# FFN input transpose moved from TensorE to a DRAM regroup plus VectorE 32×32 block transposes

A Trainium2 kernel in raw Bass, reviewed for correctness before it was run.

## The reference

~~~python
import numpy as np
import jax
import jax.numpy as jnp
def _softmax(x, axis=-1):
    return jax.nn.softmax(x, axis=axis)
def _gelu(x):
    return jax.nn.gelu(x, approximate=True)
def _silu(x):
    return jax.nn.silu(x)
def _sigmoid(x):
    return jax.nn.sigmoid(x)
def _layernorm(x, axis=-1, eps=1e-05):
    m = jnp.mean(x, axis=axis, keepdims=True)
    v = jnp.var(x, axis=axis, keepdims=True)
    return (x - m) / jnp.sqrt(v + eps)
def _scatter_add(tgt, idx, src, axis=0):
    return tgt.at[idx].add(src)
def _segment_sum(src, seg, n):
    return jax.ops.segment_sum(src, seg, n)
kernel_name = 'mk_flamingo_gated_d1_seqx_r2_535196'
def setup_inputs(seed: int=0):
    np.random.seed(seed)
    _w = jnp.asarray
    def _rec_inputs():
        import jax
        import jax.numpy as jnp
        _rk = jax.random.key(seed)
        x = -0.0002928 + 1 * jax.random.normal(jax.random.fold_in(_rk, 1), (16, 512, 512), jnp.float32)
        _lenS = 512 - jax.random.randint(jax.random.fold_in(_rk, 7), (16,), 0, max(1, 512 // 4) + 1, jnp.int32)
        _lenS2 = 77 - jax.random.randint(jax.random.fold_in(_rk, 8), (16,), 0, max(1, 77 // 4) + 1, jnp.int32)
        _ctx_1024P = jax.random.normal(jax.random.fold_in(_rk, 11), (16, 16, 512), jnp.float32)
        _ctx_1024c = jax.random.dirichlet(jax.random.fold_in(_rk, 511), 0.3 * jnp.ones((16,), jnp.float32), (16, 77))
        _ctx_1024t = jnp.einsum('bsk,bkd->bsd', _ctx_1024c, _ctx_1024P)
        _ctx_1024t = _ctx_1024t * jax.lax.rsqrt(jnp.mean(jnp.square(_ctx_1024t)) + 1e-12) * 0.953939
        ctx_1024 = -1.39393e-06 + 0.999914 * (_ctx_1024t + 0.3 * jax.random.normal(jax.random.fold_in(_rk, 611), (16, 77, 512), jnp.float32))
        _g = jax.random.normal(jax.random.fold_in(_rk, 9001), (2, 1), jnp.float32)
        _g = jnp.sign(_g) * jnp.maximum(jnp.abs(_g), 1.0) + (_g == 0) * 1.0
        g_xattn = _g[0]
        g_ffn = _g[1]
        return (x, ctx_1024, g_xattn, g_ffn)
    x, ctx_1024, g_xattn, g_ffn = _rec_inputs()
    def _L0_xattn_setup():
        import jax, jax.numpy as jnp
        import numpy as np
        DIM = 512
        N_HEADS = 16
        HEAD_DIM = DIM // N_HEADS
        B, N, M = (2, 1024, 1024)
        key = jax.random.key(seed)
        ks = jax.random.split(key, 10)
        s = 1.0 / np.sqrt(DIM)
        return {'x1': jax.random.normal(ks[0], (B, N, DIM), dtype=jnp.float32), 'x2': jax.random.normal(ks[1], (B, M, DIM), dtype=jnp.float32), 'Wq': jax.random.normal(ks[2], (DIM, DIM), dtype=jnp.float32) * s, 'bq': jnp.zeros((DIM,), dtype=jnp.float32), 'Wk': jax.random.normal(ks[3], (DIM, DIM), dtype=jnp.float32) * s, 'bk': jnp.zeros((DIM,), dtype=jnp.float32), 'Wv': jax.random.normal(ks[4], (DIM, DIM), dtype=jnp.float32) * s, 'bv': jnp.zeros((DIM,), dtype=jnp.float32), 'Wo': jax.random.normal(ks[5], (DIM, DIM), dtype=jnp.float32) * s, 'bo': jnp.zeros((DIM,), dtype=jnp.float32)}
    _L0_xattn_all = _L0_xattn_setup()
    _L0_xattn_in = {k: v for k, v in _L0_xattn_all.items() if k in ('Wq', 'bq', 'Wk', 'bk', 'Wv', 'bv', 'Wo', 'bo')}
    del _L0_xattn_all
    def _L0_ffn_setup():
        import jax, jax.numpy as jnp
        import numpy as np
        B, S, D_MODEL, D_FF = (4, 1024, 512, 2048)
        def _quantum_transform(hidden, theta, w_real, w_imag):
            imag = w_imag * jnp.sin(theta + hidden * 0.1)
            quantum_phase = jnp.cos(theta) * w_real + jnp.sin(theta) * w_imag
            return hidden + quantum_phase * imag * 0.1
        key = jax.random.key(seed)
        ks = jax.random.split(key, 8)
        return {'x': jax.random.normal(ks[0], (B, S, D_MODEL), dtype=jnp.float32), 'W1': jax.random.normal(ks[1], (D_MODEL, D_FF), dtype=jnp.float32) * (1.0 / np.sqrt(D_MODEL)), 'b1': jnp.zeros((D_FF,), dtype=jnp.float32), 'quantum_phases': jax.random.normal(ks[2], (D_FF,), dtype=jnp.float32) * (2.0 * np.pi), 'quantum_weights_real': jax.random.normal(ks[3], (D_FF,), dtype=jnp.float32) * 0.1, 'quantum_weights_imag': jax.random.normal(ks[4], (D_FF,), dtype=jnp.float32) * 0.1, 'W2': jax.random.normal(ks[5], (D_FF, D_MODEL), dtype=jnp.float32) * (1.0 / np.sqrt(D_FF)), 'b2': jnp.zeros((D_MODEL,), dtype=jnp.float32)}
    _L0_ffn_all = _L0_ffn_setup()
    _L0_ffn_in = {k: v for k, v in _L0_ffn_all.items() if k in ('W1', 'b1', 'quantum_phases', 'quantum_weights_real', 'quantum_weights_imag', 'W2', 'b2')}
    del _L0_ffn_all
    return {'x': x, 'ctx_1024': ctx_1024, 'g_xattn': g_xattn, 'g_ffn': g_ffn, 'L0_xattn_Wq': _L0_xattn_in['Wq'], 'L0_xattn_bq': _L0_xattn_in['bq'], 'L0_xattn_Wk': _L0_xattn_in['Wk'], 'L0_xattn_bk': _L0_xattn_in['bk'], 'L0_xattn_Wv': _L0_xattn_in['Wv'], 'L0_xattn_bv': _L0_xattn_in['bv'], 'L0_xattn_Wo': _L0_xattn_in['Wo'], 'L0_xattn_bo': _L0_xattn_in['bo'], 'L0_ffn_W1': _L0_ffn_in['W1'], 'L0_ffn_b1': _L0_ffn_in['b1'], 'L0_ffn_quantum_phases': _L0_ffn_in['quantum_phases'], 'L0_ffn_quantum_weights_real': _L0_ffn_in['quantum_weights_real'], 'L0_ffn_quantum_weights_imag': _L0_ffn_in['quantum_weights_imag'], 'L0_ffn_W2': _L0_ffn_in['W2'], 'L0_ffn_b2': _L0_ffn_in['b2']}
def reference(x, ctx_1024, g_xattn, g_ffn, L0_xattn_Wq, L0_xattn_bq, L0_xattn_Wk, L0_xattn_bk, L0_xattn_Wv, L0_xattn_bv, L0_xattn_Wo, L0_xattn_bo, L0_ffn_W1, L0_ffn_b1, L0_ffn_quantum_phases, L0_ffn_quantum_weights_real, L0_ffn_quantum_weights_imag, L0_ffn_W2, L0_ffn_b2):
    import jax
    import jax.numpy as jnp
    def _L0_xattn_ref(x1, x2, Wq, bq, Wk, bk, Wv, bv, Wo, bo):
        import jax, jax.numpy as jnp
        import numpy as np
        DIM = 512
        N_HEADS = 16
        HEAD_DIM = DIM // N_HEADS
        B, N, M = (2, 1024, 1024)
        b, n, _ = x1.shape
        m = x2.shape[1]
        q = x1 @ Wq.T + bq
        k = x2 @ Wk.T + bk
        v = x2 @ Wv.T + bv
        q = q.reshape(b, n, N_HEADS, HEAD_DIM).transpose(0, 2, 1, 3)
        k = k.reshape(b, m, N_HEADS, HEAD_DIM).transpose(0, 2, 1, 3)
        v = v.reshape(b, m, N_HEADS, HEAD_DIM).transpose(0, 2, 1, 3)
        scale = 1.0 / jnp.sqrt(jnp.asarray(HEAD_DIM, dtype=q.dtype))
        scores = jnp.einsum('bhnd,bhmd->bhnm', q, k) * scale
        attn = jax.nn.softmax(scores, axis=-1)
        o = jnp.einsum('bhnm,bhmd->bhnd', attn, v)
        o = o.transpose(0, 2, 1, 3).reshape(b, n, DIM)
        return o @ Wo.T + bo
    def _L0_ffn_ref(x, W1, b1, quantum_phases, quantum_weights_real, quantum_weights_imag, W2, b2):
        import jax, jax.numpy as jnp
        import numpy as np
        B, S, D_MODEL, D_FF = (4, 1024, 512, 2048)
        def _quantum_transform(hidden, theta, w_real, w_imag):
            imag = w_imag * jnp.sin(theta + hidden * 0.1)
            quantum_phase = jnp.cos(theta) * w_real + jnp.sin(theta) * w_imag
            return hidden + quantum_phase * imag * 0.1
        hidden = jnp.einsum('bsd,df->bsf', x, W1) + b1
        q = _quantum_transform(hidden, quantum_phases, quantum_weights_real, quantum_weights_imag)
        act = jax.nn.relu(q)
        return jnp.einsum('bsf,fd->bsd', act, W2) + b2
    x = x + jnp.tanh(g_xattn[0]) * _L0_xattn_ref(_layernorm(x, axis=-1), ctx_1024, L0_xattn_Wq, L0_xattn_bq, L0_xattn_Wk, L0_xattn_bk, L0_xattn_Wv, L0_xattn_bv, L0_xattn_Wo, L0_xattn_bo)
    x = x + jnp.tanh(g_ffn[0]) * _L0_ffn_ref(_layernorm(x, axis=-1), L0_ffn_W1, L0_ffn_b1, L0_ffn_quantum_phases, L0_ffn_quantum_weights_real, L0_ffn_quantum_weights_imag, L0_ffn_W2, L0_ffn_b2)
    return x
_drawn_inputs = setup_inputs
def setup_inputs(seed=0):
    import zlib
    import numpy as np
    out = dict(_drawn_inputs(seed))
    spreads = {'L0_xattn_bq': (0.0, 0.499),
     'L0_xattn_bk': (0.0, 2.0),
     'L0_xattn_bv': (0.0, 0.1),
     'L0_xattn_bo': (0.0, 0.1),
     'L0_ffn_b1': (0.0, 0.1),
     'L0_ffn_b2': (0.0, 0.1)}
    factors = {'L0_ffn_quantum_phases': 8.0,
     'L0_ffn_quantum_weights_real': 41.783,
     'L0_ffn_quantum_weights_imag': 8.0}
    for name, (base, spread) in spreads.items():
        noise = np.random.default_rng([zlib.crc32(name.encode()), seed]).standard_normal(out[name].shape)
        drawn = base * np.exp(spread * noise) if base else spread * noise
        out[name] = jnp.asarray(drawn.astype(out[name].dtype))
    for name, factor in factors.items():
        out[name] = (out[name] * factor).astype(out[name].dtype)
    return out
~~~

## The kernel before

This version passed the check below.

Parts that the change does not touch are left out, as marked.

~~~python
from contextlib import ExitStack
import concourse.bass as bass
from concourse import mybir
F32 = mybir.dt.float32
F32R = mybir.dt.float32r
ALU = mybir.AluOpType
ACT = mybir.ActivationFunctionType
AX_X = mybir.AxisListType.X
P = 128
HEADS = 16
EPS = 1e-5
TWO_PI = 6.283185307179586
TWO_PI_PARTS = (6.28125, 0.00193405151367187500, TWO_PI - 6.28125 - 0.00193405151367187500)
TWO_PI_BELOW = 6.2831850051879883
ROUND_MAGIC = 12582912.0
PASSES = ((0, 0), (0, 1), (1, 0))
def matmul3(pe, out, stationary, moving, first, last):
    for n, (s, m) in enumerate(PASSES):
        mm = pe.matmul(out, stationary(s), moving(m), start=first and n == 0,
                       stop=last and n == len(PASSES) - 1)
    return mm
class Count:
    def __init__(self, done, parity):
        self.done, self.parity, self.uses = done, parity % 2, 0
    def next(self):
        self.uses += 1
        return self.done + self.uses, (self.parity + self.uses - 1) % 2
class Slot:
    pass
def gated_attention_ffn_kernel(nc, x, ctx_in, g_xattn, g_ffn, wq, bq, wk, bk, wv, bv, wo, bo,
                               w1, b1, phases, w_real, w_imag, w2, b2, out):
    B, N, D = x.shape
    M = ctx_in.shape[1]
    F = w1.shape[1]
    DH = D // HEADS
    KT = D // P
    NT = N // P
    FT = F // P
    G = D // P
    HG = P // DH
    GC = HG * M
    PC = -(-2 * GC // P)
    NC = -(-GC // P)
    FROM = (0, GC - (NC - 1) * P)
    HALF = NT // 2
    UR = HALF * HG
    CB = 4
    ROUNDS = B // CB
    ROWS = CB * M
    RT = -(-ROWS // P)
    HT = 2
    CHUNK = HT * D
    CHUNKS = 2 * FT // HT
    STAGED = 3
    SCALE = float(DH) ** -0.5
    NVEC = 4 * FT + 2 * G
    assert N == 512 and D == 512 and G == KT == NT == 4 and B % CB == 0 and NC == 3 and PC == 5 and FT == 16
    x1 = nc.dram_tensor("x1_scratch", [B, N, D], F32).ap()
    k_parts = nc.dram_tensor("k_scratch", [B, G, P, 2, M], F32).ap()
    v_parts = nc.dram_tensor("v_scratch", [B * M, 2, D], F32).ap()
    ctx_rows = ctx_in.rearrange("b m d -> (b m) d")
    x_tiles = x.rearrange("b (t p) d -> b p t d", p=P)
    x1_tiles = x1.rearrange("b (t p) d -> b p t d", p=P)
    x1_rows = x1.rearrange("b (t p) d -> (b t) p d", p=P)
    out_rows = out.rearrange("b (t p) d -> (b t) p d", p=P)
    with ExitStack() as whole:
        def sb(stack, name, shape, dt=F32):
            return stack.enter_context(nc.sbuf_tensor(name, shape, dt))
        def sem(stack, name):
            return stack.enter_context(nc.semaphore(name))
        pair_bank = [whole.enter_context(nc.psum_tensor(f"pair_bank{i}", [P, 2, 512], F32)) for i in range(2)]
        t_bank = [whole.enter_context(nc.psum_tensor(f"t_bank{i}", [P, 512], F32)) for i in range(2)]
        m_bank = [whole.enter_context(nc.psum_tensor(f"m_bank{i}", [P, 512], F32)) for i in range(2)]
        ident = sb(whole, "ident", [P, P])
        minus_half = sb(whole, "minus_half", [P, NT])
        tanh_g = sb(whole, "tanh_g", [P, 2])
# ... lines 77 to 84 left out
        sine_gain = sb(whole, "sine_gain", [P, FT])
        x_in = sb(whole, "x_in", [P, NT, D])
        stats = sb(whole, "stats", [P, NT, 6])
        moments = sb(whole, "moments", [P, 3, NT])
# ... lines 89 to 99 left out
        def sums(dve, n, tiles=range(NT)):
            dve.wait_ge(x_loaded, 16 * n)
            for tile in tiles:
                dve.bn_stats(stats[:, tile, :], x_in[:, tile, :]).then_inc(stats_ready, 1)
        def statistics(dve, n):
            dve.wait_ge(stats_ready, NT * n)
# ... lines 106 to 119 left out
        def normalise(dve, n):
            dve.wait_ge(rstd_ready, n)
            for tile in range(NT):
                dve.tensor_scalar(x_in[:, tile, :], x_in[:, tile, :], mean[:, tile:tile + 1],
                                  rstd[:, tile:tile + 1], ALU.subtract, ALU.mult).then_inc(normed, 1)
        residual = [sb(whole, f"residual{t}", [P, D]) for t in range(NT)]
        x1_stored = [sem(whole, f"x1_stored{t}") for t in range(NT)]
# ... lines 127 to 163 left out
        PIECES = len(pieces[0])
# ... lines 165 to 174 left out
        def setup():
            with ExitStack() as st:
# ... lines 177 to 211 left out
                WV_AT, WQ_AT = (VECTORS_AT + 1 + KT * i for i in range(2))
                def ctx_at(r):
                    return 1 + KT * 3 + KT * r
                X_AT = ctx_at(ROUNDS)
                WO_AT = X_AT + KT
# ... lines 217 to 224 left out
                def _(sp):
# ... lines 226 to 247 left out
                    load_weight(1, wv)
                    sp.dma_start(x_in[:, :, :], x_tiles[0]).then_inc(x_loaded, 16)
                    load_weight(2, wq)
                    sp.dma_start(bv_rows[:, :], bv.rearrange("(a d) -> a d", a=1).to_broadcast([P, D]))\
                      .then_inc(bv_loaded, 16)
                    load_weight(3, wo)
                    sp.wait_ge(t_full, CTX0_AT + KT)
                    load_context(1)
                    store_keys(0)
                    store_values(0)
                    with sp.Fori(1, ROUNDS - 1) as r:
                        sp.wait_ge(t_full, ctx_at(r) + KT)
                        load_context(r + 1)
                        store_keys(r)
                        store_values(r)
                    store_keys(ROUNDS - 1)
                    sp.wait_ge(t_full, X_AT + KT)
                    sp.dma_start(x_in[:, :, :], x_tiles[1]).then_inc(x_loaded, 16)
                    store_values(ROUNDS - 1)
                    for stored in k_stored + v_stored:
                        sp.wait_ge(stored, 16 * ROUNDS)
                @block.gpsimd
                def _(pool):
                    pool.memset(minus_half[:, :], -0.5)
                    pool.memset(ident[:, :], 0.0).then_inc(zeroed, 1)
                    pool.wait_ge(zeroed, 1)
                    pool.affine_select(out=ident[:, :], in_=ident[:, :], compare_op=ALU.not_equal, fill=1.0,
# ... lines 275 to 287 left out
                def _(pe):
                    def transpose_weight(i, at):
                        for kt in range(KT):
# ... lines 291 to 295 left out
                            if t > 3:
                                pe.wait_ge(t_split, t - 3)
                            for ot in range(KT):
                                tr = pe.transpose(s_bank[t % 4][:, ot * P:(ot + 1) * P],
                                                  w_raw[i][:, ot, kt * P:(kt + 1) * P], ident[:, :])
                            tr.then_inc(t_full, 1)
                    def transpose_context(r, at):
                        pe.wait_ge(ctx_loaded, 16 * RT * (r + 1))
                        for kt in range(KT):
                            pe.wait_ge(t_split, at + kt - 3)
                            for j in range(RT):
                                n = v_rows(j)
                                tr = pe.transpose(ctx_bank(at, kt)[:, P * j:P * j + n],
                                                  ctx_raw[0:n, j, kt * P:(kt + 1) * P], ident[0:n, 0:n])
                            tr.then_inc(t_full, 1)
                    def keys(r, at):
                        for g in range(G):
                            if not (isinstance(r, int) and r == 0 and g < 2):
                                pe.wait_ge(proj_split, G * r + g - 1)
                            for kt in range(KT):
                                if g == 0:
                                    pe.wait_ge(t_split, at + kt + 1)
                                mm = matmul3(pe, m_bank[g % 2][:, 0:ROWS],
                                             lambda p: wkT[p][:, kt, g * P:(g + 1) * P],
                                             lambda p: ctxT[p][:, kt, :], kt == 0, kt == KT - 1)
                            mm.then_inc(proj_full, 1)
                    def values(r):
                        for j in range(RT):
                            if isinstance(r, int) and r == 0:
                                if j == 0:
                                    pe.wait_ge(t_split, WV_AT + KT)
                            elif j == 0:
                                pe.wait_ge(v_summed, RT * r)
# ... lines 329 to 339 left out
                    pe.wait_ge(vectors_loaded, 16 * 8)
                    pe.wait_ge(t_split, VECTORS_AT - 3)
                    pe.transpose(s_bank[VECTORS_AT % 4][:, 0:NVEC], vector_rows[:, :], ident[0:NVEC, 0:NVEC])\
                      .then_inc(t_full, 1)
                    keys(0, CTX0_AT)
                    transpose_weight(1, WV_AT)
# ... lines 346 to 352 left out
                    keys(ROUNDS - 1, ctx_at(ROUNDS - 1))
                    pe.wait_ge(normed, NT)
                    for kt in range(KT):
                        pe.wait_ge(t_split, X_AT + kt - 3)
                        for tile in range(NT):
                            tr = pe.transpose(s_bank[(X_AT + kt) % 4][:, tile * P:(tile + 1) * P],
                                              x_in[:, tile, kt * P:(kt + 1) * P], ident[:, :])
                        tr.then_inc(t_full, 1)
                    transpose_weight(3, WO_AT)
                    values(ROUNDS - 1)
                    pe.wait_ge(t_split, X_AT + KT)
                    pe.wait_ge(proj_split, G * ROUNDS - 1)
                    for kt in range(KT):
# ... lines 366 to 369 left out
                def _(act):
                    def weight_hi(parts, at):
                        for kt in range(KT):
                            act.wait_ge(t_full, at + kt + 1)
                            act.activation(parts[0][:, kt, :], s_bank[(at + kt) % 4][:, :], ACT.Copy).then_inc(t_hi, 1)
                    def context_hi(at, kts=range(KT)):
                        for kt in kts:
                            act.wait_ge(t_full, at + kt + 1)
                            act.activation(ctxT[0][:, kt, :], ctx_bank(at, kt)[:, 0:ROWS], ACT.Copy).then_inc(t_hi, 1)
                    def keys_hi(r):
                        for g in range(G):
# ... lines 381 to 385 left out
                    def values_hi(r, j):
# ... lines 387 to 389 left out
                        n = v_rows(j)
                        act.activation(v_pair[j][0:n, 0, :], v_sum[j][0:n, :], ACT.Copy).then_inc(v_hi, 1)
                    row = 0
                    for vec in (b1, phases, w_real, w_imag, bq, bk):
# ... lines 394 to 400 left out
                    context_hi(CTX0_AT)
                    act.wait_ge(t_split, VECTORS_AT + 1)
                    keys_hi(0)
                    weight_hi(wvT, WV_AT)
# ... lines 405 to 423 left out
                    for kt in range(KT):
                        act.wait_ge(t_full, X_AT + kt + 1)
                        act.activation(xT[0][0][:, kt, :], s_bank[(X_AT + kt) % 4][:, :], ACT.Copy).then_inc(t_hi, 1)
                    weight_hi(woT, WO_AT)
                    for j in range(RT):
# ... lines 429 to 433 left out
                def _(dve):
                    def weight_lo(parts, at):
                        for kt in range(KT):
                            dve.wait_ge(t_hi, hi_number(at + kt))
                            dve.tensor_tensor(parts[1][:, kt, :], s_bank[(at + kt) % 4][:, :],
                                              parts[0][:, kt, :].bitcast(F32), ALU.subtract).then_inc(t_split, 1)
                    def context_lo(at, kts=range(KT)):
                        for kt in kts:
                            dve.wait_ge(t_hi, hi_number(at + kt))
                            dve.tensor_tensor(ctxT[1][:, kt, :], ctx_bank(at, kt)[:, 0:ROWS],
                                              ctxT[0][:, kt, :].bitcast(F32), ALU.subtract).then_inc(t_split, 1)
                    def keys_lo(r, gs=range(G)):
                        for g in gs:
                            dve.wait_ge(proj_hi, G * r + g + 1)
                            dve.scalar_tensor_tensor(out=kT[:, g, :, 1, :],
                                                     in0=m_bank[g % 2][:, 0:ROWS].rearrange("p (b m) -> p b m", m=M),
                                                     scalar=bk_col[:, g:g + 1], in1=kT[:, g, :, 0, :].bitcast(F32),
                                                     op0=ALU.add, op1=ALU.subtract).then_inc(proj_split, 1)
                    def values_sum(r, j):
                        n = v_rows(j)
# ... lines 454 to 456 left out
                    def values_lo(r, j):
                        n = v_rows(j)
                        dve.wait_ge(v_hi, RT * r + j + 1)
                        dve.tensor_tensor(v_pair[j][0:n, 1, :], v_sum[j][0:n, :], v_pair[j][0:n, 0, :].bitcast(F32),
                                          ALU.subtract).then_inc(v_split, 1)
                    steps = [0]
                    def stepped(instruction):
# ... lines 464 to 490 left out
                    context_lo(CTX0_AT)
                    dve.wait_ge(t_full, VECTORS_AT + 1)
                    dve.tensor_copy(columns[:, :], s_bank[VECTORS_AT % 4][:, 0:NVEC]).then_inc(t_split, 1)
                    dve.wait_ge(t_split, VECTORS_AT + 1)
                    phases_in_turns()
                    for g in range(G):
# ... lines 497 to 520 left out
                    for kt in range(KT):
                        dve.wait_ge(t_hi, X_AT + kt)
                        dve.tensor_tensor(xT[0][1][:, kt, :], s_bank[(X_AT + kt) % 4][:, :],
                                          xT[0][0][:, kt, :].bitcast(F32), ALU.subtract).then_inc(t_split, 1)
                    weight_lo(woT, WO_AT)
                    for j in range(RT):
# ... lines 527 to 533 left out
        def attention(st):
# ... lines 535 to 559 left out
            FIRST, SECOND, MIDDLE, LAST, AFTER = range(5)
# ... lines 561 to 614 left out
            def _(sp):
                def load_x(source):
                    sp.dma_start(x_in[:, :, :], source).then_inc(x_loaded, 16)
                def load_residual(b, tile):
                    sp.dma_start(residual[tile][:, :], x_tiles[b, :, tile]).then_inc(residual_loaded[tile], 16)
# ... lines 620 to 625 left out
                def turn(b, parity, place):
                    for g, s in enumerate(slots_of(b, place)):
# ... lines 628 to 634 left out
                        if g == 2 and place != AFTER:
                            sp.wait_ge(t_full, s.x[1][0])
                            if isinstance(b, int) and b + 2 >= B:
                                load_x(x1_tiles[b + 2 - B])
# ... lines 639 to 689 left out
            def _(pe):
                def transpose_x(kt, n, bank, b):
                    if kt == 0:
                        pe.wait_ge(normed, NT * (b + 1))
                    if not (isinstance(n, int) and n <= 2):
                        pe.wait_ge(t_split, n - 2)
                    for tile in range(NT):
                        tr = pe.transpose(t_bank[bank][:, tile * P:(tile + 1) * P],
                                          x_in[:, tile, kt * P:(kt + 1) * P], ident[:, :])
                    tr.then_inc(t_full, 1)
                def transpose_probs(b, g, c, n, bank):
                    if c in (0, NC - 1):
                        pe.wait_ge(probs_ready, 2 * G * b + 2 * (g + (c == NC - 1)) + 2)
                    if not (isinstance(n, int) and n <= 2):
                        pe.wait_ge(t_split, n - 2)
                    for tile in range(NT):
                        tr = pe.transpose(t_bank[bank][:, tile * P:(tile + 1) * P],
                                          probs[g // 2][:, tile, c * P:(c + 1) * P], ident[:, :])
                    tr.then_inc(t_full, 1)
                def queries(parity, g, n, bank):
                    if not (isinstance(n, int) and n <= 2):
# ... lines 711 to 731 left out
                def value_product(b, g, n, bank, probs_split):
                    pe.wait_ge(t_split, probs_split)
                    if isinstance(b, int) and b == 0:
                        pe.wait_ge(first_values_loaded, 16 * PIECES * G)
# ... lines 736 to 748 left out
                def turn(b, parity, place):
                    last_heads = None
                    for g, s in enumerate(slots_of(b, place)):
# ... lines 752 to 763 left out
                        if s.queries:
                            if g == 3:
                                pe.wait_ge(t_split, x_split)
                            queries(parity ^ (g == 3), (g + 1) % G, *s.queries[:2])
                        if s.output:
# ... lines 769 to 787 left out
            def _(act):
                def bank_hi(dst, n, bank):
                    act.wait_ge(t_full, n)
                    act.activation(dst, t_bank[bank][:, :], ACT.Copy).then_inc(t_hi, 1)
                def exponentials(unit, half):
                    act.wait_ge(bias_ready, unit)
# ... lines 794 to 826 left out
            def _(dve):
                def bank_lo(dst, hi, n, bank):
                    dve.wait_ge(t_hi, n)
                    dve.tensor_tensor(dst, t_bank[bank][:, :], hi.bitcast(F32), ALU.subtract).then_inc(t_split, 1)
                def probs_lo(c, n, bank):
                    bank_lo(probsT[1][:, c, :], probsT[0][:, c, :], n, bank)
# ... lines 833 to 847 left out
                def heads_lo(parity, g, bank, h):
                    dve.wait_ge(m_hi, h)
                    dve.tensor_tensor(oT[parity][1][:, g, :], m_bank[bank][:, :], oT[parity][0][:, g, :].bitcast(F32),
                                      ALU.subtract).then_inc(m_split, 1)
                def gate_output(b, tile, n, bank):
                    dve.wait_ge(m_full, n)
# ... lines 854 to 856 left out
                def turn(b, parity, place):
                    for g, s in enumerate(slots_of(b, place)):
# ... lines 859 to 881 left out
                        if s.output:
                            gate_output(*s.output)
                        if s.score:
                            inverse(unit + 2, 1)
                        if s.x:
                            for i in range(2):
                                kt = 2 * (g - 1) + i
                                bank_lo(xT[1 - parity][1][:, kt, :], xT[1 - parity][0][:, kt, :], *s.x[i])
                        if s.finish and not s.values_first:
                            heads_lo(parity ^ (g < 2), s.back[1], *s.values[1:])
                over_batches(dve, turn)
                for tile, n, bank in outputs_after():
                    gate_output(B - 1, tile, n, bank)
        def ffn(st):
            AHEAD = 2
            LN_AT, NORM_AT = 3, 6
            XT_AT = {9: (0, 1), 10: (2, 3)}
            w1_split = [sb(st, f"w1_split{i}", [P, KT, F], F32R) for i in range(2)]
            w2_split = [sb(st, f"w2_split{i}", [P, FT, D], F32R) for i in range(2)]
            b2_rows = sb(st, "b2_rows", [P, D])
            hidden = [sb(st, f"hidden{i}", [P, N]) for i in range(2)]
            turns = sb(st, "turns", [P, N])
            sine = sb(st, "sine", [P, N])
            relu = [[sb(st, f"relu{s}_{i}", [P, N], F32R) for i in range(2)] for s in range(2)]
            b2_loaded = sem(st, "b2_loaded")
            b2_gated = sem(st, "b2_gated")
            chunk_hi = sem(st, "chunk_hi")
            chunk_split = sem(st, "chunk_split")
            t_full = sem(st, "t_full_f")
            t_hi = sem(st, "t_hi_f")
            t_split = sem(st, "t_split_f")
            h_full = sem(st, "h_full")
            h_ready = sem(st, "h_ready")
            whole_ready = sem(st, "whole_ready")
            part_ready = sem(st, "part_ready")
            sine_ready = sem(st, "sine_ready")
            mixed = sem(st, "mixed")
            relu_hi = sem(st, "relu_hi")
            relu_split = sem(st, "relu_split")
            relu_used = sem(st, "relu_used")
            y_full = sem(st, "y_full")
            y_ready = sem(st, "y_ready")
            residual_loaded = [sem(st, f"residual_loaded1_{t}") for t in range(NT)]
            residual_ready = sem(st, "residual_ready1")
            y_stored = [sem(st, f"y_stored1_{t}") for t in range(NT)]
            block = st.enter_context(nc.Block())
            def over_batches(eng, batch):
                batch(0, 0, False)
                with eng.Fori(1, B - 2, 2) as b:
                    batch(b, 1, False)
                    batch(b + 1, 0, False)
                batch(B - 1, 1, True)
            def chunk_parts(n):
                raw = w_chunk[n % STAGED]
                if n in w1_number:
                    g = w1_number.index(n)
                    return (raw[:, :].rearrange("p (k f) -> p k f", k=KT),
                            *(w1_split[i][:, :, HT * P * g:HT * P * (g + 1)] for i in range(2)))
                g = w2_number.index(n)
                return (raw[:, :].rearrange("p (f d) -> p f d", f=HT),
                        *(w2_split[i][:, HT * g:HT * (g + 1), :] for i in range(2)))
            def chunk_at(b, f):
                return f + STAGED - 1 if isinstance(b, int) and b == 0 and 1 <= f <= CHUNKS - STAGED else None
            @block.sync
            def _(sp):
                def load_residual(b, tile):
                    sp.dma_start(residual[tile][:, :], x1_tiles[b, :, tile]).then_inc(residual_loaded[tile], 16)
                def load_x(b):
                    sp.wait_ge(t_full, KT * (b - 1))
                    sp.dma_start(x_in[:, :, :], x1_tiles[b]).then_inc(x_loaded, 16)
                def store_y(b, tile):
                    sp.wait_ge(y_ready, NT * (b + 1) + tile + 1)
                    sp.dma_start(out_rows[NT * b + tile], residual[tile][:, :]).then_inc(y_stored[tile], 16)
                def outputs(b, last):
                    for tile in range(NT):
                        store_y(b, tile)
                    if not last:
                        for tile in range(NT):
                            sp.wait_ge(y_stored[tile], 16 * (b + 1))
                            load_residual(b + 1, tile)
                sp.dma_start(b2_rows[:, :], b2.rearrange("(a d) -> a d", a=1).to_broadcast([P, D])).then_inc(b2_loaded, 16)
                for tile in range(NT):
                    sp.wait_ge(x1_stored[tile], 16 * B)
                    load_residual(0, tile)
                for n in range(STAGED, CHUNKS):
                    sp.wait_ge(chunk_split, n - STAGED + 1)
                    load_chunk(sp, n)
                with sp.Fori(0, B - 2) as b:
                    load_x(b + 2)
                    outputs(b, False)
                outputs(B - 2, False)
                outputs(B - 1, True)
                for tile in range(NT):
                    sp.wait_ge(y_stored[tile], 16 * B)
            @block.gpsimd
            def _(pool):
                def batch(b, slot, last):
                    if not last:
                        rstd_of(pool, B + b + 2)
                    for tile in range(NT):
                        pool.wait_ge(residual_loaded[tile], 16 * (b + 1))
                        pool.tensor_tensor(residual[tile][:, :], residual[tile][:, :], b2_rows[:, :], ALU.add)\
                            .then_inc(residual_ready, 1)
                pool.wait_ge(b2_loaded, 16)
                pool.tensor_scalar(b2_rows[:, :], b2_rows[:, :], tanh_g[:, 1:2], 0.0, ALU.mult, ALU.add)\
                    .then_inc(b2_gated, 1)
                pool.wait_ge(b2_gated, 1)
                over_batches(pool, batch)
            @block.tensor
            def _(pe):
                def transpose_x(b, kts):
                    pe.wait_ge(normed, NT * (B + b + 1))
                    for kt in kts:
                        if not (isinstance(b, int) and b == 1 and kt < 2):
                            pe.wait_ge(t_split, KT * (b - 1) + kt - 1)
                        for tile in range(NT):
                            tr = pe.transpose(t_bank[kt % 2][:, tile * P:(tile + 1) * P],
                                              x_in[:, tile, kt * P:(kt + 1) * P], ident[:, :])
                        tr.then_inc(t_full, 1)
                def first_product(b, slot, f):
                    if isinstance(b, int) and b == 0:
                        if f % HT == 0:
                            pe.wait_ge(chunk_split, w1_number[f // HT] + 1)
                    elif f == 0:
                        pe.wait_ge(t_split, KT * b)
                    if not (isinstance(b, int) and b == 0 and f < 2):
                        pe.wait_ge(h_ready, FT * b + f - 1)
                    for kt in range(KT):
                        mm = matmul3(pe, m_bank[f % 2][:, :], lambda p: w1_split[p][:, kt, f * P:(f + 1) * P],
                                     lambda p: xT[slot][p][:, kt, :], kt == 0, kt == KT - 1)
                    mm.then_inc(h_full, 1)
                def second_product(b, f):
                    if isinstance(b, int) and b == 0 and f % HT == 0:
                        pe.wait_ge(chunk_split, w2_number[f // HT] + 1)
                    pe.wait_ge(relu_split, FT * b + f + 1)
# ... lines 1017 to 1019 left out
                        mm = matmul3(pe, pair_bank[tile // 2][:, tile % 2, :],
                                     lambda p: relu[f % 2][p][:, tile * P:(tile + 1) * P],
                                     lambda p: w2_split[p][:, f, :], f == 0, f == FT - 1)
                        if f == FT - 1:
                            mm.then_inc(y_full, 1)
                    if f < FT - 1:
                        mm.then_inc(relu_used, 1)
                def batch(b, slot, last):
                    for f in range(FT):
                        ahead = f + AHEAD
                        if ahead < FT:
                            first_product(b, slot, ahead)
                        elif not last:
                            first_product(b + 1, 1 - slot, ahead - FT)
                        second_product(b, f)
                        if f in XT_AT and not last:
                            transpose_x(b + 1, XT_AT[f])
                for f in range(AHEAD):
                    first_product(0, 0, f)
                over_batches(pe, batch)
            @block.scalar
            def _(act):
                def x_hi(b, slot, kts):
                    for kt in kts:
                        act.wait_ge(t_full, KT * (b - 1) + kt + 1)
                        act.activation(xT[slot][0][:, kt, :], t_bank[kt % 2][:, :], ACT.Copy).then_inc(t_hi, 1)
                def weight_hi(n):
                    raw, hi, _ = chunk_parts(n)
                    act.wait_ge(chunk_loaded[n % STAGED], 16 * (n // STAGED + 1))
                    act.activation(hi, raw, ACT.Copy).then_inc(chunk_hi, 1)
                def relu_of(b, f):
                    act.wait_ge(mixed, FT * b + f + 1)
                    act.activation(relu[f % 2][0][:, :], hidden[f % 2][:, :], ACT.Relu).then_inc(relu_hi, 1)
                def step(b, f):
                    act.wait_ge(h_full, FT * b + f + 1)
                    if f:
                        relu_of(b, f - 1)
                    act.activation(hidden[f % 2][:, :], m_bank[f % 2][:, :], ACT.Identity,
                                   bias=b1_col[:, f % FT:f % FT + 1])
                    act.activation(turns[:, :], m_bank[f % 2][:, :], ACT.Identity, scale=0.1 / TWO_PI,
                                   bias=turns_phase[:, f % FT:f % FT + 1]).then_inc(h_ready, 1)
                    if chunk_at(b, f) is not None:
                        weight_hi(chunk_at(b, f))
                    act.wait_ge(part_ready, FT * b + f + 1)
                    act.activation(sine[:, :], turns[:, :], ACT.Sin, scale=TWO_PI_BELOW).then_inc(sine_ready, 1)
                def batch(b, slot, last):
                    for f in range(1, FT):
                        step(b, f)
                        if f - AHEAD in XT_AT and not last:
                            x_hi(b + 1, 1 - slot, XT_AT[f - AHEAD])
                    if last:
                        act.wait_ge(relu_used, (FT - 1) * b + FT - 2)
                        relu_of(b, FT - 1)
                    else:
                        step(b, FT)
                for n in range(STAGED):
                    weight_hi(n)
                step(0, 0)
                over_batches(act, batch)
            @block.vector
            def _(dve):
                def weight_lo(n):
                    raw, hi, lo = chunk_parts(n)
                    dve.wait_ge(chunk_hi, n + 1)
                    dve.tensor_tensor(lo, raw, hi.bitcast(F32), ALU.subtract).then_inc(chunk_split, 1)
                def x_lo(b, slot, kts):
                    for kt in kts:
                        dve.wait_ge(t_hi, KT * (b - 1) + kt + 1)
                        dve.tensor_tensor(xT[slot][1][:, kt, :], t_bank[kt % 2][:, :],
                                          xT[slot][0][:, kt, :].bitcast(F32), ALU.subtract).then_inc(t_split, 1)
                def relu_lo(b, f):
                    dve.wait_ge(relu_hi, FT * b + f + 1)
                    dve.scalar_tensor_tensor(out=relu[f % 2][1][:, :], in0=hidden[f % 2][:, :], scalar=0.0,
                                             in1=relu[f % 2][0][:, :].bitcast(F32), op0=ALU.max, op1=ALU.subtract)\
                       .then_inc(relu_split, 1)
                def step(b, f):
                    if f:
                        relu_lo(b, f - 1)
                    n = FT * b + f + 1
                    dve.wait_ge(h_ready, n)
                    dve.tensor_scalar(sine[:, :], turns[:, :], ROUND_MAGIC, ROUND_MAGIC, ALU.add, ALU.subtract)\
                       .then_inc(whole_ready, 1)
                    dve.wait_ge(whole_ready, n)
                    dve.tensor_tensor(turns[:, :], turns[:, :], sine[:, :], ALU.subtract).then_inc(part_ready, 1)
                    if chunk_at(b, f) is not None:
                        weight_lo(chunk_at(b, f))
                    dve.wait_ge(sine_ready, n)
# ... lines 1107 to 1110 left out
                    for tile in range(NT):
                        dve.wait_ge(y_full, NT * b + tile + 1)
                        dve.wait_ge(residual_ready, NT * b + tile + 1)
                        dve.scalar_tensor_tensor(out=residual[tile][:, :], in0=pair_bank[tile // 2][:, tile % 2, :],
                                                 scalar=tanh_g[:, 1:2], in1=residual[tile][:, :],
                                                 op0=ALU.mult, op1=ALU.add).then_inc(y_ready, 1)
                def batch(b, slot, last):
                    for f in range(1, FT):
                        step(b, f)
                        if not last:
                            if f == LN_AT:
                                sums(dve, B + b + 2)
                                statistics(dve, B + b + 2)
                            if f == NORM_AT:
                                normalise(dve, B + b + 2)
                            if f - AHEAD in XT_AT:
                                x_lo(b + 1, 1 - slot, XT_AT[f - AHEAD])
                    if last:
                        relu_lo(b, FT - 1)
                    else:
                        step(b, FT)
                    outputs(b)
                dve.memset(sine[:, :], 0.0).then_inc(y_ready, NT)
                for n in range(STAGED):
                    weight_lo(n)
                step(0, 0)
                over_batches(dve, batch)
        setup()
        with ExitStack() as st:
            attention(st)
        att.close()
        with ExitStack() as st:
            ffn(st)
_INS = ['x', 'ctx_1024', 'g_xattn', 'g_ffn', 'L0_xattn_Wq', 'L0_xattn_bq', 'L0_xattn_Wk', 'L0_xattn_bk',
# ... lines 1145 to 1147 left out
_OUTS = [((16, 512, 512), 'float32')]
def kernel(**inputs):
# ... lines 1150 to 1155 left out
    for name in _INS:
        a = _np.ascontiguousarray(inputs[name])
        arrays[f"in_{name}_dram"] = a
        args.append(nc.dram_tensor(f"in_{name}_dram", a.shape, _mybir.dt.from_np(a.dtype), kind="ExternalInput").ap())
    for i, (shape, dtype) in enumerate(_OUTS):
        dt = _mybir.dt.from_np(_np.dtype(dtype))
        args.append(nc.dram_tensor(f"out_{i}_dram", shape, dt, kind="ExternalOutput").ap())
# ... lines 1163 to 1167 left out
~~~

## The change

The change takes the per-batch transpose of the normalised FFN input off TensorE, which then runs only the two matrix products. The sync queue stores `x_in` to a DRAM scratch split by 32-feature quadrant and reloads it so that each quadrant's features lie on their own 32 partitions. VectorE then transposes 32×32 blocks in place, and the hi/lo split reads `x_in` through the `x_quads` view instead of PSUM. Layer norm moves earlier in the batch, to `LN_AT, NORM_AT = 2, 4`, to leave time for the DMA round trip.

~~~diff
--- before.py
+++ after.py
@@ -36,8 +36,10 @@
     KT = D // P
     NT = N // P
     FT = F // P
     G = D // P
+    BLOCK = 32
+    QUADS = P // BLOCK
     HG = P // DH
     GC = HG * M
     PC = -(-2 * GC // P)
     NC = -(-GC // P)
@@ -57,8 +59,9 @@
     assert N == 512 and D == 512 and G == KT == NT == 4 and B % CB == 0 and NC == 3 and PC == 5 and FT == 16
     x1 = nc.dram_tensor("x1_scratch", [B, N, D], F32).ap()
     k_parts = nc.dram_tensor("k_scratch", [B, G, P, 2, M], F32).ap()
     v_parts = nc.dram_tensor("v_scratch", [B * M, 2, D], F32).ap()
+    quads = nc.dram_tensor("quad_scratch", [QUADS, P, NT * KT, BLOCK], F32).ap()
     ctx_rows = ctx_in.rearrange("b m d -> (b m) d")
     x_tiles = x.rearrange("b (t p) d -> b p t d", p=P)
     x1_tiles = x1.rearrange("b (t p) d -> b p t d", p=P)
     x1_rows = x1.rearrange("b (t p) d -> (b t) p d", p=P)
@@ -893,9 +896,10 @@
                 for tile, n, bank in outputs_after():
                     gate_output(B - 1, tile, n, bank)
         def ffn(st):
             AHEAD = 2
-            LN_AT, NORM_AT = 3, 6
+            LN_AT, NORM_AT = 2, 4
+            TURN_AT = {9: (0, 1), 10: (2, 3)}
             XT_AT = {9: (0, 1), 10: (2, 3)}
             w1_split = [sb(st, f"w1_split{i}", [P, KT, F], F32R) for i in range(2)]
             w2_split = [sb(st, f"w2_split{i}", [P, FT, D], F32R) for i in range(2)]
             b2_rows = sb(st, "b2_rows", [P, D])
@@ -906,9 +910,11 @@
             b2_loaded = sem(st, "b2_loaded")
             b2_gated = sem(st, "b2_gated")
             chunk_hi = sem(st, "chunk_hi")
             chunk_split = sem(st, "chunk_split")
-            t_full = sem(st, "t_full_f")
+            quads_stored = [sem(st, f"quads_stored{c}") for c in range(QUADS)]
+            quads_loaded = sem(st, "quads_loaded")
+            blocks_turned = sem(st, "blocks_turned")
             t_hi = sem(st, "t_hi_f")
             t_split = sem(st, "t_split_f")
             h_full = sem(st, "h_full")
             h_ready = sem(st, "h_ready")
@@ -923,8 +929,11 @@
             y_ready = sem(st, "y_ready")
             residual_loaded = [sem(st, f"residual_loaded1_{t}") for t in range(NT)]
             residual_ready = sem(st, "residual_ready1")
             y_stored = [sem(st, f"y_stored1_{t}") for t in range(NT)]
+            x_quads = x_in[:, :, :].rearrange("p a (t k j) -> p t a k j", t=NT, k=KT)
+            def quad_order(tile):
+                return tile.rearrange("p (t a j) -> p t a j", t=NT, a=QUADS)
             block = st.enter_context(nc.Block())
             def over_batches(eng, batch):
                 batch(0, 0, False)
                 with eng.Fori(1, B - 2, 2) as b:
@@ -946,10 +955,20 @@
             def _(sp):
                 def load_residual(b, tile):
                     sp.dma_start(residual[tile][:, :], x1_tiles[b, :, tile]).then_inc(residual_loaded[tile], 16)
                 def load_x(b):
-                    sp.wait_ge(t_full, KT * (b - 1))
+                    sp.wait_ge(t_split, KT * (b - 1))
                     sp.dma_start(x_in[:, :, :], x1_tiles[b]).then_inc(x_loaded, 16)
+                def regroup_x(b):
+                    sp.wait_ge(normed, NT * (B + b + 1))
+                    for c in range(QUADS):
+                        sp.dma_start(quads[c], x_in[:, :, :].rearrange("p t (k c j) -> p (t k) c j", c=QUADS, j=BLOCK)[:, :, c, :])\
+                          .then_inc(quads_stored[c], 16)
+                    for c in range(QUADS):
+                        sp.wait_ge(quads_stored[c], 16 * b)
+                    for c in range(QUADS):
+                        sp.dma_start(x_in[c * BLOCK:(c + 1) * BLOCK, :, :],
+                                     quads[c].rearrange("(a i) n j -> i a (n j)", i=BLOCK)).then_inc(quads_loaded, 16)
                 def store_y(b, tile):
                     sp.wait_ge(y_ready, NT * (b + 1) + tile + 1)
                     sp.dma_start(out_rows[NT * b + tile], residual[tile][:, :]).then_inc(y_stored[tile], 16)
                 def outputs(b, last):
@@ -966,10 +985,12 @@
                 for n in range(STAGED, CHUNKS):
                     sp.wait_ge(chunk_split, n - STAGED + 1)
                     load_chunk(sp, n)
                 with sp.Fori(0, B - 2) as b:
+                    regroup_x(b + 1)
                     load_x(b + 2)
                     outputs(b, False)
+                regroup_x(B - 1)
                 outputs(B - 2, False)
                 outputs(B - 1, True)
                 for tile in range(NT):
                     sp.wait_ge(y_stored[tile], 16 * B)
@@ -988,17 +1009,8 @@
                 pool.wait_ge(b2_gated, 1)
                 over_batches(pool, batch)
             @block.tensor
             def _(pe):
-                def transpose_x(b, kts):
-                    pe.wait_ge(normed, NT * (B + b + 1))
-                    for kt in kts:
-                        if not (isinstance(b, int) and b == 1 and kt < 2):
-                            pe.wait_ge(t_split, KT * (b - 1) + kt - 1)
-                        for tile in range(NT):
-                            tr = pe.transpose(t_bank[kt % 2][:, tile * P:(tile + 1) * P],
-                                              x_in[:, tile, kt * P:(kt + 1) * P], ident[:, :])
-                        tr.then_inc(t_full, 1)
                 def first_product(b, slot, f):
                     if isinstance(b, int) and b == 0:
                         if f % HT == 0:
                             pe.wait_ge(chunk_split, w1_number[f // HT] + 1)
@@ -1031,19 +1043,18 @@
                             first_product(b, slot, ahead)
                         elif not last:
                             first_product(b + 1, 1 - slot, ahead - FT)
                         second_product(b, f)
-                        if f in XT_AT and not last:
-                            transpose_x(b + 1, XT_AT[f])
                 for f in range(AHEAD):
                     first_product(0, 0, f)
                 over_batches(pe, batch)
             @block.scalar
             def _(act):
                 def x_hi(b, slot, kts):
                     for kt in kts:
-                        act.wait_ge(t_full, KT * (b - 1) + kt + 1)
-                        act.activation(xT[slot][0][:, kt, :], t_bank[kt % 2][:, :], ACT.Copy).then_inc(t_hi, 1)
+                        act.wait_ge(blocks_turned, QUADS * b)
+                        act.activation(quad_order(xT[slot][0][:, kt, :]), x_quads[:, :, :, kt, :], ACT.Copy)\
+                           .then_inc(t_hi, 1)
                 def weight_hi(n):
                     raw, hi, _ = chunk_parts(n)
                     act.wait_ge(chunk_loaded[n % STAGED], 16 * (n // STAGED + 1))
                     act.activation(hi, raw, ACT.Copy).then_inc(chunk_hi, 1)
@@ -1081,13 +1092,18 @@
                 def weight_lo(n):
                     raw, hi, lo = chunk_parts(n)
                     dve.wait_ge(chunk_hi, n + 1)
                     dve.tensor_tensor(lo, raw, hi.bitcast(F32), ALU.subtract).then_inc(chunk_split, 1)
+                def x_turn(b, groups):
+                    dve.wait_ge(quads_loaded, 16 * QUADS * b)
+                    for a in groups:
+                        dve.transpose(x_in[:, a, :], x_in[:, a, :]).then_inc(blocks_turned, 1)
                 def x_lo(b, slot, kts):
                     for kt in kts:
                         dve.wait_ge(t_hi, KT * (b - 1) + kt + 1)
-                        dve.tensor_tensor(xT[slot][1][:, kt, :], t_bank[kt % 2][:, :],
-                                          xT[slot][0][:, kt, :].bitcast(F32), ALU.subtract).then_inc(t_split, 1)
+                        dve.tensor_tensor(quad_order(xT[slot][1][:, kt, :]), x_quads[:, :, :, kt, :],
+                                          quad_order(xT[slot][0][:, kt, :].bitcast(F32)), ALU.subtract)\
+                           .then_inc(t_split, 1)
                 def relu_lo(b, f):
                     dve.wait_ge(relu_hi, FT * b + f + 1)
                     dve.scalar_tensor_tensor(out=relu[f % 2][1][:, :], in0=hidden[f % 2][:, :], scalar=0.0,
                                              in1=relu[f % 2][0][:, :].bitcast(F32), op0=ALU.max, op1=ALU.subtract)\
@@ -1122,8 +1138,10 @@
                                 sums(dve, B + b + 2)
                                 statistics(dve, B + b + 2)
                             if f == NORM_AT:
                                 normalise(dve, B + b + 2)
+                            if f in TURN_AT:
+                                x_turn(b + 1, TURN_AT[f])
                             if f - AHEAD in XT_AT:
                                 x_lo(b + 1, 1 - slot, XT_AT[f - AHEAD])
                     if last:
                         relu_lo(b, FT - 1)
~~~

## The check

The check is the build for the chip, then a run in the instruction-level simulator with its race detector on. The run must end, and the outputs must be finite and agree with the reference within bounds. The ways it can end:

A. it passes
B. a data race: two accesses to the same memory (SBUF, PSUM or DRAM) that nothing orders, a PSUM bank conflict among them
C. a semaphore race: a wait that different increments can meet, or an increment or clear that is not ordered with a wait and can change what the wait sees
D. deadlock or hang: instructions wait on each other for ever, whether the build finds the cycle, the simulator stops, or the run times out
E. NaN or inf turns up in an output or on the way
F. wrong values: finite, but they differ from the reference by more than the check allows
G. a read of memory that was never written or still holds another tile's data, or an access out of bounds
H. the build refuses the kernel: no space, an operand or instruction that the hardware rules do not allow, or a check of the builder such as low-precision accumulation
I. the chip stops the program with an error

## The review, before the run

**Program order of SP against VectorE, batch 0 (least trusted).** In batch 0 the transpose now depends on SP's queue in the FFN, which it did not before. `regroup_x(1)` is the first statement of SP's `Fori`. It sits behind the weight loop `for n in range(STAGED, CHUNKS): sp.wait_ge(chunk_split, n - STAGED + 1)`.
- With FT = 16, HT = 2 and STAGED = 3, CHUNKS is 16. The last trip, n = 15, waits for `chunk_split >= 13`.
- Only `weight_lo` on VectorE increments `chunk_split`, by one per chunk. Chunks 0–2 are split up front. After that `chunk_at(0, f)` gives chunk f + 2 inside `step(0, f)`.
- After `step(0, 9)`, chunk 11 is done and the count is 12. The count of 13 comes from chunk 12 in `step(0, 10)`.
- Right after `step(0, 9)`, `TURN_AT = {9: (0, 1), ...}` makes VectorE run `x_turn(1, (0, 1))`. Its first act is `dve.wait_ge(quads_loaded, 16 * QUADS * b)`, which is 64.
- Only `regroup_x(1)` raises `quads_loaded`, and SP cannot reach it. SP holds at n = 15 wanting 13, and VectorE holds at 12 wanting 64.

ScalarE cannot break the cycle. It may finish `weight_hi(12)`, but it then waits for `part_ready` of f = 10, which VectorE must give. TensorE stalls on `h_ready` and `relu_split`.

The old code had no such edge. `x_lo` at f = 11 and 12 depended on ScalarE and TensorE only, and SP's `load_x(2)` could come late. Moving the layer norm to f = 2 and 4 does not help, because SP is held by chunks and not by `normed`.

**Later batches.** There are no chunk waits here. `regroup_x(b+1)` needs `normed` at NT·(B+b+2), produced at f = 4 of batch b. `load_x(b+2)` needs `t_split` at KT·(b+1), produced by f = 12. `outputs(b)` follows both. This order would work.

**Layout.**
- The store gives `quads[c][p, 4t+k, j]` = x[token 128t+p, feature 128k+32c+j].
- The reload puts token 128t+32a+i at `x_in[32c+i, a, (4t+k)*32+j]`.
- A block transpose swaps i and j, so partition 32c+j holds the feature and the free index holds i.
- `x_quads[:, :, :, kt, :]` and `quad_order` then both run in token order 128t+32a+j. This is correct.

The Trainium skill's "VectorE: DVE Perf Modes" page says the VectorE transpose works on independent 32×32 blocks, which is what this layout uses.

**`x_in` reuse.**
- SP waits for `quads_stored[c] >= 16 * b` on all four semaphores before the reload overwrites `x_in`.
- The next `load_x` waits on `t_split`. That follows `t_hi`, so both ScalarE and VectorE have finished reading.

**`quads` reuse.** The next store follows `normed`, `x_loaded`, `t_split` and `quads_loaded` in a chain, so the earlier reads are complete.

**Semaphore counts.**
- `quads_loaded` gains 64 per batch, and the wait is for the full total.
- `blocks_turned` gains 4 per batch, against `QUADS * b`.
- `t_hi` and `t_split` still gain 4 per batch.

**`xT` overwrite without TensorE's transpose signal.** ScalarE has already waited for `h_full` of batch b before `x_hi(b+1, ...)`. TensorE's earlier products on that slot therefore precede it. VectorE inherits this through `t_hi`.

**PSUM.** `t_bank` is no longer used in the FFN, so there is no new bank sharing.

**Operand shapes.** The split reads use three free dimensions (t, a, j). The DMA runs are at least 128 bytes and step partitions only in dim 0 on the SBUF side. The fp32 in-place transpose carries a small risk of refusal.

**Numerics.** The data movement is exact and the hi/lo split is unchanged.

Chances: A 2%, B 1%, C 1%, D 93%, E 0.5%, F 1%, G 0.5%, H 1%, I 0%.

Forecast: D.

## The result

The version deadlocked.

~~~text
DeadlockException: Deadlock detected!
simulate(): machine quiescent with 43 timeline(s) still parked — deadlock:
  core 0 I-6059: parked on SemWait { wait: SyncWait { sync_type: semaphore, id: 178, ant_name: Some("chunk_split"), wait_mode: sem_ge_imm, wait_value: Some(13), wait_reg: None }, receive_overhead_ns: 0 }
  core 0 I-6226: parked on SemWait { wait: SyncWait { sync_type: semaphore, id: 104, ant_name: Some("var_ready"), wait_mode: sem_ge_reg, wait_value: None, wait_reg: Some("Pool_tmp_6223") }, receive_overhead_ns: 35 }
  core 0 I-6554: parked on DeviceAcquire { device: Engine { engine: PE, component: WAIT_STAGE }, role: OTHER, parts: DeviceParts { mask: 65535, mode: 0 } }
  core 0 I-6554: parked on SemWait { wait: SyncWait { sync_type: semaphore, id: 194, ant_name: Some("relu_split"), wait_mode: sem_ge_imm, wait_value: Some(10), wait_reg: None }, receive_overhead_ns: 29 }
  core 0 I-6555: parked on DeviceAcquire { device: Engine { engine: PE, component: WAIT_STAGE }, role: OTHER, parts: DeviceParts { mask: 65535, mode: 0 } }
  core 0 I-6556: parked on DeviceAcquire { device: Engine { engine: PE, component: WAIT_STAGE }, role: OTHER, parts: DeviceParts { mask: 65535, mode: 0 } }
  core 0 I-6557: parked on DeviceAcquire { device: Engine { engine: PE, component: WAIT_STAGE }, role: OTHER, parts: DeviceParts { mask: 65535, mode: 0 } }
  core 0 I-6558: parked on DeviceAcquire { device: Engine { engine: PE, component: WAIT_STAGE }, role: OTHER, parts: DeviceParts { mask: 65535, mode: 0 } }
  core 0 I-6559: parked on DeviceAcquire { device: Engine { engine: PE, component: WAIT_STAGE }, role: OTHER, parts: DeviceParts { mask: 65535, mode: 0 } }
  core 0 I-6560: parked on DeviceAcquire { device: Engine { engine: PE, component: WAIT_STAGE }, role: OTHER, parts: DeviceParts { mask: 65535, mode: 0 } }
  core 0 I-6561: parked on DeviceAcquire { device: Engine { engine: PE, component: WAIT_STAGE }, role: OTHER, parts: DeviceParts { mask: 65535, mode: 0 } }
  core 0 I-8173: parked on SemWait { wait: SyncWait { sync_type: semaphore, id: 190, ant_name: Some("part_ready"), wait_mode: sem_ge_imm, wait_value: Some(11), wait_reg: None }, receive_overhead_ns: 8 }
  core 0 I-8175: parked on Devic
~~~

## Why

**The fault.** Two waits point at each other across the SP queue and the VectorE queue, in batch 0 of the FFN.

In SP's code, the weight loop comes first and the regroup after it:

`for n in range(STAGED, CHUNKS):` / `sp.wait_ge(chunk_split, n - STAGED + 1)`, and only then `with sp.Fori(0, B - 2) as b:` / `regroup_x(b + 1)`.

CHUNKS is 2·16/2 = 16 and STAGED is 3, so the last trip, n = 15, waits for 15 − 3 + 1 = 13. That is the value in the tool's line for `chunk_split`.

In VectorE's code, `weight_lo(0..2)` give 3. `chunk_at(0, f)` then adds chunk f + 2 in `step(0, f)`. After `step(0, 9)`, chunk 11 is done and the count is 12. The thirteenth increment belongs to chunk 12, in `step(0, 10)`.

Between those two steps the change puts `x_turn(b + 1, TURN_AT[f])`, because TURN_AT has key 9. It begins with `dve.wait_ge(quads_loaded, 16 * QUADS * b)`, which is 64 for b = 1. Only `regroup_x` raises `quads_loaded`, and on SP it stands behind the n = 15 wait. So VectorE waits for SP's regroup, and SP waits for VectorE's chunk 12.

**The other parked lines follow.**
- `relu_split` at 10 is TensorE's `second_product(0, 9)`. The increment is `relu_lo(0, 9)`, the first act of VectorE's `step(0, 10)`.
- `part_ready` at 11 is ScalarE's `step(0, 10)`. The increment is also in VectorE's `step(0, 10)`.
- `var_ready`, with its wait value held in a Pool register, fits Pool being in its loop and waiting for a later batch's statistics. `rstd_of` is left out, so this reading is from names.

The first two place VectorE before the body of `step(0, 10)`. SP has passed its wait for 12, which places VectorE past the chunk split of `step(0, 9)`. The Pool line is consistent with this but does not place VectorE so closely. The counters only rise, so timing cannot open the cycle.

**Repair.** None is shown. A small one is one line, not run:

`TURN_AT = {10: (0, 1), 11: (2, 3)}`

The first `x_turn` then follows `step(0, 10)`, when `chunk_split` is 13. SP issues chunk 15, enters its loop and runs `regroup_x(1)`, whose `normed` wait was met at f = 4. At f = 11 VectorE runs the second `x_turn` before `x_lo`, so `blocks_turned` reaches 4. ScalarE's `x_hi` at f = 11 comes after its own `step(0, 11)`, whose `part_ready` VectorE has already given. This removes the cycle rather than hiding it, but VectorE sits idle for the DRAM round trip in batch 0.

A repair that keeps TURN_AT, also not run, would issue `regroup_x(1)` inside the chunk loop and start SP's `Fori` regroups one batch later. It must come after the load of chunk 6, because `normed` needs `step(0, 4)`, which splits chunk 6. It must come before the n = 15 wait.

The earlier `LN_AT, NORM_AT = 2, 4`, the `x_quads` and `quad_order` views and the `load_x` wait on `t_split` have no part in this cycle.

**Not settled.** The printed text breaks off before any `quads_loaded` line, so VectorE's own wait is inferred from the code and from what the other engines lack. The build accepted the program, but no `x_turn` block transpose ran. The new layout, its values and its freedom from races are therefore untested.

## On a chip

Yes: each engine follows its own instruction stream and the two waits hold each other whatever the timing, so the kernel would hang until the execute times out. This rests on the code, and on the Trainium skill's "Debugging Trainium Hangs", which lists an unsatisfiable set of semaphore waits as a cause of kernel hangs; no chip run is shown.

## The review in hindsight

The review was right. The deciding step was to place SP's last weight wait and VectorE's first `x_turn` in code order with numbers: "SP holds at n = 15 wanting 13, and VectorE holds at 12 wanting 64." The tool printed the 13. The review also said that ScalarE would stop at `part_ready` of f = 10, and the tool printed 11, which is that step.

One detail was wrong: "TensorE stalls on `h_ready` and `relu_split`." ScalarE's `step(0, 10)` raises `h_ready` to 11 before it parks. TensorE's `first_product(0, 11)` needs only 10, so it passes. TensorE then stops at `second_product(0, 9)`, on `relu_split` alone. This does not affect the forecast.

## What to carry to other kernels

When work moves to another engine's queue, list everything that already stands before it in that queue, and check that none of those waits needs an increment that comes after the new consumer's wait. Count the last trip of each earlier loop with real numbers; here one step decided it, 12 against 13. Treat the first batch separately, because start-up loads such as the weight chunks exist only there and a steady-state trace will not show the cycle.
